# Same-engine ordering on the Vector queue around the dense node pipeline and the edge buffers of a two-layer GNN kernel

A Trainium2 kernel in raw Bass, reviewed for correctness before it was run.

## The reference

~~~python
import numpy as np
import jax
import jax.numpy as jnp
def _softmax(x, axis=-1):
    return jax.nn.softmax(x, axis=axis)
def _gelu(x):
    return jax.nn.gelu(x, approximate=True)
def _silu(x):
    return jax.nn.silu(x)
def _sigmoid(x):
    return jax.nn.sigmoid(x)
def _layernorm(x, axis=-1, eps=1e-05):
    m = jnp.mean(x, axis=axis, keepdims=True)
    v = jnp.var(x, axis=axis, keepdims=True)
    return (x - m) / jnp.sqrt(v + eps)
def _scatter_add(tgt, idx, src, axis=0):
    return tgt.at[idx].add(src)
def _segment_sum(src, seg, n):
    return jax.ops.segment_sum(src, seg, n)
kernel_name = 'mk_gnn_resnorm_d2_gnn_r64_6d0bc6'
def setup_inputs(seed: int=0):
    np.random.seed(seed)
    _w = jnp.asarray
    def _rec_inputs():
        import jax
        import jax.numpy as jnp
        _gk = jax.random.key(seed)
        x = -0.0002928 + 1 * jax.random.normal(jax.random.fold_in(_gk, 1), (100000, 64), jnp.float32)
        src = jax.random.randint(jax.random.fold_in(_gk, 2), (25000,), 0, 100000, jnp.int32)
        dst = jax.random.randint(jax.random.fold_in(_gk, 3), (25000,), 0, 100000, jnp.int32)
        _o = jnp.argsort(dst, stable=True)
        src = src[_o]
        dst = dst[_o]
        edge_attr_32 = 0.000189758 + 1.00013 * jax.random.normal(jax.random.fold_in(_gk, 11), (25000, 32), jnp.float32)
        edge_weight = jax.random.uniform(jax.random.fold_in(_gk, 13), (25000,), jnp.float32, 0.0, 0.999999)
        edge_weight_n2 = jax.random.uniform(jax.random.fold_in(_gk, 14), (25000,), jnp.float32, 0.0, 0.999999)
        return (x, src, dst, edge_attr_32, edge_weight, edge_weight_n2)
    x, src, dst, edge_attr_32, edge_weight, edge_weight_n2 = _rec_inputs()
    def _L0_gnn_setup():
        import jax, jax.numpy as jnp
        import numpy as np
        N, E, D_IN, D_OUT = (1024, 16384, 64, 64)
        EPS = 1e-08
        key = jax.random.key(seed)
        ks = jax.random.split(key, 8)
        h = jax.random.normal(ks[0], (N, D_IN), dtype=jnp.float32)
        edge_index = jax.random.randint(ks[1], (2, E), 0, N, dtype=jnp.int64 if jax.config.jax_enable_x64 else jnp.int32)
        adj_v = jax.random.uniform(ks[2], (E,), dtype=jnp.float32)
        deg_v = jax.random.uniform(ks[3], (E,), dtype=jnp.float32)
        W = jax.random.normal(ks[4], (D_IN, D_OUT), dtype=jnp.float32) / np.sqrt(D_IN)
        b = jax.random.normal(ks[5], (D_OUT,), dtype=jnp.float32) * 0.01
        deg_coeff = jnp.array([0.5, 0.0], dtype=jnp.float32)
        coeff_param = jnp.zeros((3,), dtype=jnp.float32)
        scale_param = 2.0 * jnp.ones((1,), dtype=jnp.float32)
        return {'h': h, 'edge_index': edge_index, 'adj_v': adj_v, 'deg_v': deg_v, 'W': W, 'b': b, 'deg_coeff': deg_coeff, 'coeff_param': coeff_param, 'scale_param': scale_param}
    _L0_gnn_all = _L0_gnn_setup()
    _L0_gnn_in = {k: v for k, v in _L0_gnn_all.items() if k in ('W', 'b', 'deg_coeff', 'coeff_param', 'scale_param')}
    del _L0_gnn_all
    def _L1_gnn_setup():
        import jax, jax.numpy as jnp
        import numpy as np
        N_NODES = 100000
        N_EDGES = 25000
        NODE_DIM = 64
        EDGE_DIM = 32
        HIDDEN = 64
        key = jax.random.key(seed)
        ks = jax.random.split(key, 12)
        def lin(k, out_d, in_d):
            bound = 1.0 / np.sqrt(in_d)
            kw, kb = jax.random.split(k)
            W = jax.random.uniform(kw, (out_d, in_d), jnp.float32, -bound, bound)
            b = jax.random.uniform(kb, (out_d,), jnp.float32, -bound, bound)
            return (W, b)
        x = jax.random.normal(ks[0], (N_NODES, NODE_DIM), jnp.float32)
        edge_index = jax.random.randint(ks[1], (2, N_EDGES), 0, N_NODES, jnp.int64)
        edge_feat = jax.random.normal(ks[2], (N_EDGES, EDGE_DIM), jnp.float32)
        We1, be1 = lin(ks[3], HIDDEN, NODE_DIM * 2 + EDGE_DIM)
        We2, be2 = lin(ks[4], HIDDEN, HIDDEN)
        Wn1, bn1 = lin(ks[5], HIDDEN, NODE_DIM + HIDDEN)
        Wn2, bn2 = lin(ks[6], HIDDEN, HIDDEN)
        return {'x': x, 'edge_index': edge_index, 'edge_feat': edge_feat, 'We1': We1, 'be1': be1, 'We2': We2, 'be2': be2, 'Wn1': Wn1, 'bn1': bn1, 'Wn2': Wn2, 'bn2': bn2}
    _L1_gnn_all = _L1_gnn_setup()
    _L1_gnn_in = {k: v for k, v in _L1_gnn_all.items() if k in ('We1', 'be1', 'We2', 'be2', 'Wn1', 'bn1', 'Wn2', 'bn2')}
    del _L1_gnn_all
    return {'x': x, 'src': src, 'dst': dst, 'edge_attr_32': edge_attr_32, 'edge_weight': edge_weight, 'edge_weight_n2': edge_weight_n2, 'L0_gnn_W': _L0_gnn_in['W'], 'L0_gnn_b': _L0_gnn_in['b'], 'L0_gnn_deg_coeff': _L0_gnn_in['deg_coeff'], 'L0_gnn_coeff_param': _L0_gnn_in['coeff_param'], 'L0_gnn_scale_param': _L0_gnn_in['scale_param'], 'L1_gnn_We1': _L1_gnn_in['We1'], 'L1_gnn_be1': _L1_gnn_in['be1'], 'L1_gnn_We2': _L1_gnn_in['We2'], 'L1_gnn_be2': _L1_gnn_in['be2'], 'L1_gnn_Wn1': _L1_gnn_in['Wn1'], 'L1_gnn_bn1': _L1_gnn_in['bn1'], 'L1_gnn_Wn2': _L1_gnn_in['Wn2'], 'L1_gnn_bn2': _L1_gnn_in['bn2']}
def reference(x, src, dst, edge_attr_32, edge_weight, edge_weight_n2, L0_gnn_W, L0_gnn_b, L0_gnn_deg_coeff, L0_gnn_coeff_param, L0_gnn_scale_param, L1_gnn_We1, L1_gnn_be1, L1_gnn_We2, L1_gnn_be2, L1_gnn_Wn1, L1_gnn_bn1, L1_gnn_Wn2, L1_gnn_bn2):
    import jax
    import jax.numpy as jnp
    def _L0_gnn_ref(h, edge_index, adj_v, deg_v, W, b, deg_coeff, coeff_param, scale_param):
        import jax, jax.numpy as jnp
        import numpy as np
        N, E, D_IN, D_OUT = (1024, 16384, 64, 64)
        EPS = 1e-08
        n_nodes = h.shape[0]
        Wh = h @ W + b
        row, col = (edge_index[0], edge_index[1])
        sc = jax.nn.softplus(deg_coeff[0] * deg_v + deg_coeff[1])
        Wr = Wh[row]
        Wc = Wh[col]
        dot = jnp.sum(Wr * Wc, axis=-1)
        nr = jnp.sqrt(jnp.sum(Wr * Wr, axis=-1))
        nc = jnp.sqrt(jnp.sum(Wc * Wc, axis=-1))
        sim = dot / jnp.maximum(nr * nc, EPS)
        sim_pos = jax.nn.relu(sim)
        sim_neg = -jax.nn.relu(-sim)
        no_diag = (row != col).astype(Wh.dtype)
        base = adj_v * sc * no_diag
        prop_pos = jax.ops.segment_sum((base * sim_pos)[:, None] * Wc, row, num_segments=n_nodes)
        prop_neg = jax.ops.segment_sum((base * sim_neg)[:, None] * Wc, row, num_segments=n_nodes)
        coeff = jax.nn.softmax(coeff_param)
        scale = jax.nn.softplus(scale_param)
        return scale * (coeff[0] * prop_pos + coeff[1] * prop_neg + coeff[2] * Wh)
    def _L1_gnn_ref(x, edge_index, edge_feat, We1, be1, We2, be2, Wn1, bn1, Wn2, bn2):
        import jax, jax.numpy as jnp
        import numpy as np
        N_NODES = 100000
        N_EDGES = 25000
        NODE_DIM = 64
        EDGE_DIM = 32
        HIDDEN = 64
        row, col = (edge_index[0], edge_index[1])
        m_input = jnp.concatenate([x[row], x[col], edge_feat], axis=-1)
        h = jax.nn.silu(m_input @ We1.T + be1)
        m_ij = jax.nn.silu(h @ We2.T + be2)
        agg = jax.ops.segment_sum(m_ij, row, num_segments=x.shape[0])
        h2 = jax.nn.silu(jnp.concatenate([x, agg], axis=-1) @ Wn1.T + bn1)
        return h2 @ Wn2.T + bn2
    edge_index = jnp.stack([src, dst])
    x = _layernorm(x + _L0_gnn_ref(x, edge_index, edge_weight, edge_weight_n2, L0_gnn_W, L0_gnn_b, L0_gnn_deg_coeff, L0_gnn_coeff_param, L0_gnn_scale_param), axis=-1)
    x = _layernorm(x + _L1_gnn_ref(x, edge_index, edge_attr_32, L1_gnn_We1, L1_gnn_be1, L1_gnn_We2, L1_gnn_be2, L1_gnn_Wn1, L1_gnn_bn1, L1_gnn_Wn2, L1_gnn_bn2), axis=-1)
    return x
_drawn_inputs = setup_inputs
def setup_inputs(seed=0):
    import zlib
    import numpy as np
    out = dict(_drawn_inputs(seed))
    spreads = {'L0_gnn_coeff_param': (0.0, 0.1)}
    factors = {'edge_attr_32': 8.0,
     'edge_weight': 5.346,
     'edge_weight_n2': 8.0,
     'L0_gnn_b': 7.852,
     'L0_gnn_deg_coeff': 8.0,
     'L1_gnn_We1': 8.0,
     'L1_gnn_be1': 41.218,
     'L1_gnn_We2': 8.0,
     'L1_gnn_be2': 64.0,
     'L1_gnn_bn1': 3.562}
    for name, (base, spread) in spreads.items():
        noise = np.random.default_rng([zlib.crc32(name.encode()), seed]).standard_normal(out[name].shape)
        drawn = base * np.exp(spread * noise) if base else spread * noise
        out[name] = jnp.asarray(drawn.astype(out[name].dtype))
    for name, factor in factors.items():
        out[name] = (out[name] * factor).astype(out[name].dtype)
    return out
~~~

## The kernel before

This version failed with a data race:

~~~text
RaceCondition: Single-core race (core 0)
WRITE(x1d0) without proper synchronization with prior op READ(x1d0) which is DVE instruction #180, but this WRITE is only synchronized with DVE instructions through #179.
Prior Instruction I-4547 : DVE TensorTensor out=[dt.float32@vd_set:[[512, 128], [1, 512]]] in=[dt.float32@p_o_set:[[512, 128], [1, 512]], dt.float32@x1d0_set:[[512, 128], [1, 512]]] op=AluOpType.add  update:S[vd_set]++1
Current Instruction I-4551 : DVE TensorTensor out=[dt.float32@x1d0_set:[[512, 128], [1, 512]]] in=[dt.float32@p_e_set:[[512, 128], [1, 512]], dt.float32@ry_set+8:[[24, 128], [1, 8], [0, 64]]] op=AluOpType.mult  update:S[x1d_set]++1
~~~

Parts that the change does not touch are left out, as marked.

~~~python
import concourse.bass as bass
from concourse import mybir
from contextlib import ExitStack
F32 = mybir.dt.float32
I32 = mybir.dt.int32
ALU = mybir.AluOpType
ACT = mybir.ActivationFunctionType
AXX = mybir.AxisListType.X
class Chain:
    def __init__(self, eng, sem):
        self.eng, self.sem, self.n, self.passed = eng, sem, 0, 0
    def mark(self, ins):
        ins.then_inc(self.sem, 1)
        self.n += 1
        return self.n
    def need(self, n):
        self.eng.wait_ge(self.sem, self.passed + n)
        self.eng.nop(nofuse=True)
    def step(self, ins):
        self.need(self.mark(ins))
def wait(eng, sem, value):
    if isinstance(value, int) and value <= 0:
# ... lines 23 to 25 left out
LAG = 5
# ... lines 27 to 42 left out
def gnn(nc, x, src, dst, edge_attr, edge_w, edge_w2, W, b, deg_coeff, coeff_param, scale_param,
        We1, be1, We2, be2, Wn1, bn1, Wn2, bn2, out):
    N, F = x.shape
    E, EF = edge_attr.shape
    P = 128
    T = -(-E // P)
    G = 4
    GROUPS = T // G
    assert T == GROUPS * G
    FULL = E // T
    REST = E - FULL * T
    assert FULL == P - 1
    TRASH = N
    R = 8
    CH = P * R
    HALF = GROUPS
    B_STEP = -(-(N - CH - HALF * CH) // (HALF - 1))
    B0 = N - CH - (HALF - 1) * B_STEP
    assert B0 <= HALF * CH and B_STEP <= CH
    EPS_LN, EPS_SIM = 1e-5, 1e-8
    ZR = -(-(N + P) // (GROUPS * P)) * P
    sums = nc.dram_tensor("prop_sums", [GROUPS * ZR, F], F32, kind="Internal").ap()
    aggs = nc.dram_tensor("message_sums", [GROUPS * ZR, F], F32, kind="Internal").ap()
    src_rows = nc.dram_tensor("src_rows", [1 + T, P], F32, kind="Internal").ap()
    ctx = ExitStack()
    with ctx:
        def sb(name, shape, dt=F32):
            return ctx.enter_context(nc.sbuf_tensor(name, shape, dt))
        def ps(name):
            return ctx.enter_context(nc.psum_tensor(name, [P, 512], F32))
        def sem(name):
            return ctx.enter_context(nc.semaphore(name))
# ... lines 75 to 141 left out
        NE = 2 * G
# ... lines 143 to 167 left out
        x1t_set = sem("x1t_set"); hd_ps = sem("hd_ps"); hd_set = sem("hd_set"); od_ps = sem("od_ps")
        vd_set = sem("vd_set"); sqv_set = sem("sqv_set"); var2_set = sem("var2_set")
        od_set = sem("od_set"); od_out = sem("od_out")
        a_gi = sem("a_gi"); a_xg = [sem("a_xg0"), sem("a_xg1")]
# ... lines 172 to 176 left out
        b_srcb = sem("b_srcb"); b_same = sem("b_same"); b_v = sem("b_v"); b_sq = sem("b_sq"); b_var = sem("b_var")
        b_x1 = sem("b_x1"); b_ef = sem("b_ef"); b_xt_ps = sem("b_xt_ps"); b_xt = sem("b_xt"); b_keep = sem("b_keep")
        b_h_ps = sem("b_h_ps"); b_h = sem("b_h"); b_m_ps = sem("b_m_ps"); b_m0 = sem("b_m0"); b_m = sem("b_m")
        b_sum_ps = sem("b_sum_ps"); b_sum = sem("b_sum"); b_acc = sem("b_acc"); b_chain = sem("b_chain")
# ... lines 181 to 195 left out
        N_EDGE = 8
        N_WEIGHT = 22
# ... lines 198 to 341 left out
        def _(pe):
# ... lines 343 to 378 left out
            def dense_o(d):
                wait(pe, hd_set, d + 1)
                wait(pe, vd_set, d)
                with_row(p_o, hd, n2_w[:, :], n2row8).then_inc(od_ps, 1)
            def group_sum(p, q, done):
# ... lines 384 to 420 left out
            def body_b(i, q, h):
                g, d = i - 2, i - 3 + HALF
                if live(g):
                    wait(pe, b_x1, g + 1)
                    wait(pe, hd_set, d)
                    for j in range(G):
# ... lines 427 to 481 left out
        def _(act):
            A = nc.scalar.activation
# ... lines 484 to 500 left out
                nc.scalar.copy(gi[q][:, :, :], gat_idx[:, grp(i), :]).then_inc(done, 1)
            def dense_xt(d):
                wait(act, xd_t, d + 1)
                wait(act, zd_ps, d)
                nc.scalar.copy(xdt[:, :], p_d[:, :]).then_inc(xdt_set, 1)
            def dense_sq(d):
                wait(act, zd_ps, d + 1)
                wait(act, var1_set, d)
                A(sqd[:, :], p_e[:, :], ACT.Square).then_inc(sqd_set, 1)
            def dense_x1t(d):
                wait(act, x1d_t, d + 1)
                wait(act, hd_ps, d)
                nc.scalar.copy(x1t[:, :], p_x[:, :]).then_inc(x1t_set, 1)
            def dense_silu(d):
                wait(act, hd_ps, d + 1)
                wait(act, od_ps, d)
                A(hd[:, :], p_t[:, :], ACT.Silu, bias=bn1_col[:, :]).then_inc(hd_set, 1)
            def dense_sqv(d):
                wait(act, vd_set, d + 1)
                wait(act, var2_set, d)
                A(sqv[:, :], vd[:, :], ACT.Square).then_inc(sqv_set, 1)
            def keep_sum(p, g, q, sum_ps, acc, done):
                wait(act, sum_ps, g + 1)
                wait(act, acc, (g - 1) * (16 * G))
                nc.scalar.copy(si[q][:, :], sct_idx[:, grp(g)])
                nc.scalar.copy(sm[q][:, :, :].rearrange("p g f -> p (g f)"), p[:, 0:G * F]).then_inc(done, 1)
            def body_a(i, q, h):
                if live(i):
                    wait(act, a_xt_ps, i + 1)
                    wait(act, a_wh_ps, i)
                    nc.scalar.copy(xt[:, :], p_t[:, :]).then_inc(a_xt, 1)
                    copy_gi(i + 2, q, a_gi)
                if live(i - 3):
                    dense_x1t(i - 3)
                if live(i - 1):
                    wait(act, a_wh, i)
                    wait(act, a_n2, i - 1)
                    A(sq[:, :, :], wh[:, :, :], ACT.Square).then_inc(a_sq, 1)
                if live(i - 3):
                    dense_silu(i - 3)
                    wait(act, a_idx, i - 3 + 1)
                    keep_sum(p_x, i - 3, 1 - q, a_sum_ps, a_acc, a_sum)
                if live(i - 4):
                    dense_sqv(i - 4)
                if live(i - 1):
                    dense_sq(i - 1)
                if live(i):
                    dense_xt(i)
            def body_b(i, q, h):
                g = i - 2
                if live(i - 1):
                    wait(act, b_xt_ps, i - 1)
                    nc.scalar.copy(efg[:, :], ef[:, grp(i - 1), :].rearrange("p g f -> p (g f)")).then_inc(b_ef, 1)
                if live(g):
                    wait(act, b_xt_ps, g + 1)
                    wait(act, b_h_ps, g)
                    nc.scalar.copy(xt[:, :], p_t[:, :])
                    nc.scalar.copy(eft[:, :], p_x[:, 0:P]).then_inc(b_xt, 1)
                    nc.scalar.copy(y_all[:, grp(g), 0:F], x1e[:, :, 0:F]).then_inc(b_keep, 1)
                if live(i - 3):
                    dense_x1t(i - 3 + HALF)
                    wait(act, b_m0, i - 3 + 1)
                    wait(act, b_sum_ps, i - 3)
                    A(msg[:, :, :], prod[:, :, :], ACT.Silu).then_inc(b_m, 1)
                if live(g):
                    wait(act, b_h_ps, g + 1)
                    wait(act, b_m_ps, g)
                    A(ht[:, :], p_w[0:F, :], ACT.Silu, bias=be1_col[:, :]).then_inc(b_h, 1)
                if live(i - 3):
                    dense_silu(i - 3 + HALF)
                if live(i - 4):
                    dense_sqv(i - 4 + HALF)
                if live(i):
                    wait(act, b_v, i + 1)
                    wait(act, b_var, i)
                    A(sq[:, :, :], wh[:, :, :], ACT.Square).then_inc(b_sq, 1)
                    copy_gi(i + 2, q, b_gi)
                if live(i - 1):
                    dense_sq(i - 1 + HALF)
                if live(i):
                    dense_xt(i + HALF)
                if live(i - 3):
                    keep_sum(p_s, i - 3, 1 - q, b_sum_ps, b_acc, b_sum)
            def body_c(i, q, h):
                if live(i):
                    wait(act, c_xt_ps, i - 1)
                    nc.scalar.copy(xg[q][:, :, 0:F], y_all[:, grp(i), 0:F]).then_inc(c_x1, 1)
                if live(i - 1):
                    wait(act, c_v, i)
                    wait(act, c_var, i - 1)
                    A(sq[:, :, 0:F], wh[:, :, 0:F], ACT.Square).then_inc(c_sq, 1)
                if live(i):
                    wait(act, c_xt_ps, i + 1)
                    wait(act, c_h_ps, i)
                    nc.scalar.copy(xt[:, :], p_t[:, :]).then_inc(c_xt, 1)
                    wait(act, c_h_ps, i + 1)
                    wait(act, c_o_ps, i)
                    A(ht[:, :], p_w[0:F, :], ACT.Silu, bias=bn1_col[0:F, :]).then_inc(c_h, 1)
                    copy_gi(i + 2, q, c_gi)
            def first_gi(done):
                copy_gi(0, 0, done)
                copy_gi(1, 1, done)
            act.wait_ge(idx_set, 1)
            first_gi(a_gi)
            over_groups(act, GROUPS, body_a)
            act.wait_ge(a_acc, 16 * T)
            first_gi(b_gi)
            over_groups(act, GROUPS, body_b)
            act.wait_ge(b_acc, 16 * T)
            first_gi(c_gi)
            over_groups(act, GROUPS, body_c)
        @block.vector
        def _(dve):
            V = nc.vector
            TT, TS, STT = V.tensor_tensor, V.tensor_scalar, V.scalar_tensor_tensor
            V.memset(src_i[96:P, :], N + P - 1)
            V.memset(dst_i[96:P, :], 0)
            V.memset(ew[96:P, :], 0.0)
            V.memset(ew2[96:P, :], 0.0).then_inc(pads_set, 1)
            V.memset(ef[96:P, :, :], 0.0).then_inc(zero_set, 1)
            V.memset(zero[:, :], 0.0)
            V.memset(stage, 0.0).then_inc(zero_set, 1)
            ch = Chain(dve, dve_chain)
            ch.step(V.memset(wh_w[:, :], 0.0))
            ch.step(V.memset(z_w[:, :], 0.0))
            ch.step(V.memset(wc_w[:, :], 0.0))
            ch.step(V.memset(n2_w[:, :], 0.0))
            dve.wait_ge(consts_set, 1)
            dve.wait_ge(edges_in, 16 * N_EDGE)
            V.tensor_copy(src_f[:, :], src_i[:, :]).then_inc(src_f_set, 1)
            dve.wait_ge(src_f_set, 1)
            ch.step(V.tensor_copy(dst_f[:, :], dst_i[:, :]))
            V.memset(gat_idx[:, T:T + 2 * G, :], 0)
            TS(gat_idx[:, 0:T, 0], src_f[:, :], float(N - 1), None, ALU.min)
            TS(gat_idx[:, 0:T, 1], dst_f[:, :], float(N - 1), None, ALU.min).then_inc(idx_set, 1)
            ch.step(TS(off_trash[:, :], src_f[:, :], lane[:, :], None, ALU.subtract))
            dve.wait_ge(params_in, 48)
            ch.step(TS(ew2[:, :], ew2[:, :], par[:, 4:5], par[:, 5:6], ALU.mult, ALU.add))
            ch.step(TS(tmp_b[:, :], ew2[:, :], -1.0, None, ALU.mult))
            ch.step(TT(tmp_a[:, :], ew2[:, :], tmp_b[:, :], ALU.min))
            ch.step(V.tensor_reduce(pe_[:, 4:5], par[:, 0:3], AXX, ALU.max))
            ch.step(TS(pe_[:, 0:3], par[:, 0:3], pe_[:, 4:5], None, ALU.subtract))
            ch.step(TS(pe_[:, 5:6], par[:, 3:4], -1.0, None, ALU.mult))
            TT(pe_[:, 3:4], pe_[:, 5:6], par[:, 3:4], ALU.min).then_inc(exp_in, 1)
            dve.wait_ge(exps, 2)
            ch.step(STT(tmp_b[:, :], ew2[:, :], 0.0, tmp_a[:, :], ALU.max, ALU.add))
            ch.step(TT(base[:, :], tmp_b[:, :], ew[:, :], ALU.mult))
            ch.step(TT(tmp_b[:, :], src_f[:, :], dst_f[:, :], ALU.not_equal))
            ch.step(TT(base[:, :], base[:, :], tmp_b[:, :], ALU.mult))
            ch.step(STT(pe_[:, 6:7], par[:, 3:4], 0.0, pe_[:, 3:4], ALU.max, ALU.add))
            ch.step(V.tensor_reduce(pe_[:, 5:6], pe_[:, 0:3], AXX, ALU.add))
            ch.step(V.reciprocal(pe_[:, 7:8], pe_[:, 5:6]))
            ch.step(TS(cs[:, :], pe_[:, 0:3], pe_[:, 7:8], pe_[:, 6:7], ALU.mult, ALU.mult))
            dve.wait_ge(weights_in, 16 * (N_WEIGHT - 3))
            def centre(to, of, mean):
                ch.step(V.tensor_reduce(mean, of, AXX, ALU.add))
                ch.step(TS(mean, mean, 1.0 / F, None, ALU.mult))
                ch.step(TS(to, of, mean, None, ALU.subtract))
            centre(w2c[:, :], w2x[:, :], wmean[:, :])
            centre(brow_c[:, :], brow[:, :], rmean[:, 0:1])
            centre(bn2_c[:, :], bn2_row[:, :], rmean[:, 1:2])
            ch.step(TS(zrow[:, :], brow_c[:, :], cs[:, 2:3], None, ALU.mult))
            for r in range(R):
                V.tensor_copy(zrow8[:, r, :], zrow[0:1, :])
                ch.step(V.tensor_copy(n2row8[:, r, :], bn2_c[0:1, :]))
            ch.step(TT(w2z[:, :], ident[:, 0:F], ident[:, F:P], ALU.add))
            ch.step(TS(w2z[:, :], w2z[:, :], -1.0 / F, None, ALU.add))
            ch.step(STT(w2z[:, :], w2c[:, :], cs[:, 2:3], w2z[:, :], ALU.mult, ALU.add))
            for lo, hi in ((0, F), (F, P)):
                V.tensor_copy(wh_w[lo:hi, lo:hi], w2x[lo:hi, :])
                ch.step(V.tensor_copy(z_w[lo:hi, lo:hi], w2z[lo:hi, :]))
            ch.step(V.tensor_copy(wc_w[F:P, :], w2c[F:P, :]))
            dve.wait_ge(wt_set, 1)
            for lo, hi in ((0, F), (F, P)):
                centre(n2_w[lo:hi, lo:hi], wt[lo:hi, 8, lo:hi], rmean[lo:hi, 2:3])
            V.tensor_copy(rmean[:, 2:3], rmean[:, 1:2]).then_inc(weights_set, 1)
            dve.wait_ge(weights_set, 2)
            dve.wait_ge(ef_in, 32)
            def r8(a):
                return a[:, :].rearrange("p (r f) -> p r f", f=F)
            V1, V2 = slice(NE, NE + R), slice(NE + R, NE + 2 * R)
            def bc(a, n):
                return a.unsqueeze(2).to_broadcast([P, a.shape[1], n])
            def rsqrt_step(ch, k):
                if k:
                    ch.need(ch.root)
                y, v, w = ry[:, :], rv[:, :], rw[:, :]
                if k == 0:
                    ins = TS(w.bitcast(I32), v.bitcast(I32), 1, None, ALU.logical_shift_right)
                elif k == 1:
                    ins = TS(y.bitcast(I32), w.bitcast(I32), -1.0, float(0x5F3759DF), ALU.mult, ALU.add)
                elif k % 3 == 2:
                    ins = TT(w, y, y, ALU.mult)
                elif k % 3 == 0:
                    ins = STT(w, w, -0.5, v, ALU.mult, ALU.mult)
                else:
                    ins = STT(y, w, 1.5, y, ALU.add, ALU.mult)
                ch.root = ch.mark(ins)
            ROOT_STEPS = 11
            def dense_x1(d, q):
                TT(r8(x1d[q]), r8(p_e), bc(ry[:, V1], F), ALU.mult).then_inc(x1d_set, 1)
            def dense_out(d):
                wait(dve, od_out, d * 16)
                TT(r8(od), r8(vd), bc(ry[:, V2], F), ALU.mult).then_inc(od_set, 1)
            def dense_v(d, q):
                wait(dve, od_ps, d + 1)
                wait(dve, od_set, d)
                TT(vd[:, :], p_o[:, :], x1d[q][:, :], ALU.add).then_inc(vd_set, 1)
            def dense_var1(d):
                wait(dve, sqd_set, d + 1)
                V.tensor_reduce(raw[:, V1], r8(sqd), AXX, ALU.add).then_inc(var1_set, 1)
            def dense_var2(d):
                wait(dve, sqv_set, d + 1)
                V.tensor_reduce(raw[:, V2], r8(sqv), AXX, ALU.add).then_inc(var2_set, 1)
            def same_src(i, q, srcb_in, done):
                wait(dve, srcb_in, i * 16 + 16)
                TT(same[q][:, :, :], srcb[:, :, :], src_f[:, grp(i)].unsqueeze(2).to_broadcast([P, G, P]),
                   ALU.is_equal).then_inc(done, 1)
            def halves(a):
                return a[:, :, :].rearrange("p g (h f) -> p (g h) f", f=F)
            def variances(ch, cols):
                return ch.mark(TS(rv[:, cols], raw[:, cols], 1.0 / F, EPS_LN, ALU.mult, ALU.add))
            ch = Chain(dve, a_chain)
            ch.step(V.memset(raw[:, :], 1.0))
            ch.step(V.memset(rv[:, :], 1.0))
            def body_a(i, q, h):
                roots = live(i - 2) or live(i - 5)
                new, old = live(i - 1), live(i - 2)
                def root(k):
                    if roots:
                        rsqrt_step(ch, k)
                if roots:
                    wait(dve, var1_set, min_int(i - 1, GROUPS))
                    wait(dve, var2_set, i - 4)
                    ch.need(variances(ch, slice(NE, NE + 2 * R)))
                root(0)
                if old:
                    wait(dve, a_sum_ps, i - 3)
                    same_src(i - 2, q, a_srcb, a_same)
                root(1)
                if new:
                    wait(dve, a_wh_ps, i)
                    wait(dve, a_sq, i - 1)
                    TT(halves(wh), r8(p_w), brow[:, :].unsqueeze(1).to_broadcast([P, R, F]), ALU.add).then_inc(a_wh, 1)
                root(2)
                if old:
                    wait(dve, a_same, i - 1)
                    t = ch.mark(TT(before[:, :, :], same[q][:, :, :],
                                   lower[:, :].unsqueeze(1).to_broadcast([P, G, P]), ALU.mult))
                root(3)
                if new:
                    ch.mark(TT(whc[1 - q][:, :, :], p_s[:, 0:G * F].rearrange("p (g f) -> p g f", f=F),
                               brow_c[:, :].unsqueeze(1).to_broadcast([P, G, F]), ALU.add))
                root(4)
                if new:
                    TT(y_all[:, grp(i - 1), :].rearrange("p g (h f) -> p (g h) f", f=F), r8(p_z),
                       zrow[:, :].unsqueeze(1).to_broadcast([P, R, F]), ALU.add).then_inc(a_y, 1)
                root(5)
                if old:
                    ch.need(t)
                    t = ch.mark(V.tensor_reduce(cnt[:, :], before[:, :, :], AXX, ALU.add))
                root(6)
                if new:
                    wait(dve, a_wh, i)
                    tp = ch.mark(TT(prod[:, :, :], wh[:, :, 0:F], wh[:, :, F:2 * F], ALU.mult))
                if old:
                    ch.need(t)
                    t = ch.mark(TS(cnt[:, :], cnt[:, :], 0.0, None, ALU.is_equal))
                root(7)
                if new:
                    ch.need(tp)
                    ch.mark(V.tensor_reduce(dot[1 - q][:, :], prod[:, :, :], AXX, ALU.add))
                if old:
                    ch.need(t)
                    t = ch.mark(TT(cnt[:, :], cnt[:, :], off_trash[:, grp(i - 2)], ALU.mult))
                root(8)
                if new:
                    wait(dve, a_sq, i)
                    V.tensor_reduce(n2[:, :, :].rearrange("p g h -> p (g h)"), halves(sq), AXX, ALU.add).then_inc(a_n2, 1)
                root(9)
                if old:
                    ch.need(t)
                    TS(sct_idx[:, grp(i - 2)], cnt[:, :], lane[:, :], None, ALU.add).then_inc(a_idx, 1)
                root(10)
                if roots:
                    ch.need(ch.root)
                if old:
                    t = ch.mark(TT(dot[q][:, :], dot[q][:, :], ry[:, 0:G], ALU.mult))
                if live(i - 5):
                    dense_out(i - 5)
                if old:
                    ch.need(t)
                    ch.mark(TS(sc1[:, :], dot[q][:, :], 0.0, cs[:, 0:1], ALU.max, ALU.mult))
                    t = ch.mark(TS(sc2[:, :], dot[q][:, :], 0.0, cs[:, 1:2], ALU.min, ALU.mult))
                if live(i - 4):
                    dense_v(i - 4, q)
                if old:
                    ch.need(t)
                    t = ch.mark(TT(sc1[:, :], sc1[:, :], sc2[:, :], ALU.add))
                    dense_x1(i - 2, q)
                    ch.need(t)
                    t = ch.mark(TT(sc1[:, :], sc1[:, :], base[:, grp(i - 2)], ALU.mult))
                if new:
                    wait(dve, a_n2, i)
                    tn = ch.mark(TT(nn[:, :], n2[:, :, 0], n2[:, :, 1], ALU.mult))
                if old:
                    ch.need(t)
                    wait(dve, a_sum_ps, i - 2)
                    TT(msg[:, :, :], whc[q][:, :, :], bc(sc1[:, :], F), ALU.mult).then_inc(a_msg, 1)
                if new:
                    ch.need(tn)
                    tn = ch.mark(TS(rv[:, 0:G], nn[:, :], EPS_SIM ** 2, None, ALU.max))
                if live(i - 4):
                    dense_var2(i - 4)
                if new:
                    dense_var1(i - 1)
                    ch.need(tn)
            over_groups(dve, GROUPS, body_a, ch, A_STEPS)
            dve.wait_ge(a_sum_ps, GROUPS)
            ch = Chain(dve, b_chain)
            def body_b(i, q, h):
                roots = live(i - 1) or live(i - 5)
                def root(k):
                    if roots:
                        rsqrt_step(ch, k)
                if roots:
                    wait(dve, b_var, min_int(i, GROUPS))
                    wait(dve, var1_set, min_int(i - 1, GROUPS) + HALF)
                    wait(dve, var2_set, i - 4 + HALF)
                    ch.need(variances(ch, slice(0, NE + 2 * R)))
                root(0)
                if live(i - 3):
                    wait(dve, b_sum_ps, i - 4)
                    same_src(i - 3, 1 - q, b_srcb, b_same)
                root(1)
                if live(i - 3):
                    wait(dve, b_m_ps, i - 3 + 1)
                    wait(dve, b_m, i - 3)
                    TT(prod[:, :, :], p_z[:, 0:G * F].rearrange("p (g f) -> p g f", f=F),
                       be2_row[:, :].unsqueeze(1).to_broadcast([P, G, F]), ALU.add).then_inc(b_m0, 1)
                for k in range(2, ROOT_STEPS):
                    root(k)
                if roots:
                    ch.need(ch.root)
                if live(i - 1):
                    wait(dve, b_keep, i - 1)
                    wait(dve, b_xt_ps, i - 1)
                    TT(halves(x1e), halves(wh), bc(ry[:, 0:NE], F), ALU.mult).then_inc(b_x1, 1)
                if live(i - 5):
                    dense_out(i - 5 + HALF)
                if live(i - 4):
                    dense_v(i - 4 + HALF, q)
                if live(i - 2):
                    dense_x1(i - 2 + HALF, q)
                if live(i):
                    wait(dve, b_pg[q], (h + 1) * (32 * G))
                    TT(wh[:, :, :], y_all[:, grp(i), :], xg[q][:, :, :], ALU.add).then_inc(b_v, 1)
                if live(i - 4):
                    dense_var2(i - 4 + HALF)
                if live(i):
                    wait(dve, b_sq, i + 1)
                    V.tensor_reduce(raw[:, 0:NE], halves(sq), AXX, ALU.add).then_inc(b_var, 1)
                if live(i - 1):
                    dense_var1(i - 1 + HALF)
            over_groups(dve, GROUPS, body_b, ch, B_STEPS)
            dve.wait_ge(b_acc, 16 * T)
            ch = Chain(dve, c_chain)
            def body_c(i, q, h):
                if live(i - 1):
                    wait(dve, c_o_ps, i)
                    ch.step(TT(prod[:, :, :], p_z[:, 0:G * F].rearrange("p (g f) -> p g f", f=F),
                               bn2_c[:, :].unsqueeze(1).to_broadcast([P, G, F]), ALU.add))
                    TT(wh[:, :, 0:F], prod[:, :, :], y_all[:, grp(i - 1), 0:F], ALU.add).then_inc(c_v, 1)
                    wait(dve, c_srcb, i * 16)
                    TT(same[0][:, :, :], srcb[:, :, :], src_f[:, grp(i - 1)].unsqueeze(2).to_broadcast([P, G, P]),
                       ALU.is_equal).then_inc(c_eq, 1)
                    wait(dve, c_sq, i)
                    V.tensor_reduce(raw[:, 0:G], sq[:, :, 0:F], AXX, ALU.add).then_inc(c_var, 1)
                    wait(dve, c_var, i)
                    ch.need(variances(ch, slice(0, NE)))
                    rsqrt_step(ch, 0)
                    t = ch.mark(V.tensor_reduce(cnt[:, :], same[0][:, :, :], AXX, ALU.add))
                    rsqrt_step(ch, 1)
                    ch.need(t)
                    t = ch.mark(TS(cnt[:, :], cnt[:, :], 0.0, float(N), ALU.is_gt, ALU.mult))
                    rsqrt_step(ch, 2)
                    ch.need(t)
                    for done in c_sct:
                        wait(dve, done, (i - 2) * (8 * G))
                    TT(si[1 - q][:, :], cnt[:, :], sct_idx[:, grp(i - 1)], ALU.max).then_inc(c_idx, 1)
                    for k in range(3, ROOT_STEPS):
                        rsqrt_step(ch, k)
                    ch.need(ch.root)
                    TT(sm[1 - q][:, :, :], wh[:, :, 0:F], bc(ry[:, 0:G], F), ALU.mult).then_inc(c_out, 1)
            over_groups(dve, GROUPS, body_c, ch, C_STEPS)
_INS = ['x', 'src', 'dst', 'edge_attr_32', 'edge_weight', 'edge_weight_n2', 'L0_gnn_W', 'L0_gnn_b',
        'L0_gnn_deg_coeff', 'L0_gnn_coeff_param', 'L0_gnn_scale_param', 'L1_gnn_We1', 'L1_gnn_be1', 'L1_gnn_We2',
        'L1_gnn_be2', 'L1_gnn_Wn1', 'L1_gnn_bn1', 'L1_gnn_Wn2', 'L1_gnn_bn2']
_OUTS = [((100000, 64), 'float32')]
A_STEPS, B_STEPS, C_STEPS = 52, 24, 30
def kernel(**inputs):
    import numpy as _np
    import concourse.bacc as _bacc
    from concourse import mybir as _mybir
    from concourse.bass_utils import run_bass_kernel_spmd as _run
    nc = _bacc.Bacc("TRN2", target_bir_lowering=False, num_devices=1)
    arrays, args = {}, []
    for name in _INS:
        a = _np.ascontiguousarray(inputs[name])
        arrays[f"in_{name}_dram"] = a
        args.append(nc.dram_tensor(f"in_{name}_dram", a.shape, _mybir.dt.from_np(a.dtype), kind="ExternalInput").ap())
    for i, (shape, dtype) in enumerate(_OUTS):
        dt = _mybir.dt.from_np(_np.dtype(dtype))
        args.append(nc.dram_tensor(f"out_{i}_dram", shape, dt, kind="ExternalOutput").ap())
    gnn(nc, *args)
    r = _run(nc, [arrays], core_ids=[0])
    return r.results[0]["out_0_dram"]
~~~

## The change

The kernel overlaps edge work in groups of 512 edges with a dense pass over all nodes, written in raw Bass with hand-placed semaphores. The race detector refused a Vector write of `x1d[q]` that was not ordered behind the Vector read of the same buffer two chunks earlier. This version makes `dense_x1` wait on `vd_set` before it overwrites its half of `x1d`. It also makes the message phase wait on `b_x1` before it overwrites `wh`, so both reuses are ordered by the semaphore of the instruction that reads the old contents.

~~~diff
--- before.py
+++ after.py
@@ -697,8 +697,9 @@
                     ins = STT(y, w, 1.5, y, ALU.add, ALU.mult)
                 ch.root = ch.mark(ins)
             ROOT_STEPS = 11
             def dense_x1(d, q):
+                wait(dve, vd_set, d - 1)
                 TT(r8(x1d[q]), r8(p_e), bc(ry[:, V1], F), ALU.mult).then_inc(x1d_set, 1)
             def dense_out(d):
                 wait(dve, od_out, d * 16)
                 TT(r8(od), r8(vd), bc(ry[:, V2], F), ALU.mult).then_inc(od_set, 1)
@@ -853,8 +854,9 @@
                 if live(i - 2):
                     dense_x1(i - 2 + HALF, q)
                 if live(i):
                     wait(dve, b_pg[q], (h + 1) * (32 * G))
+                    wait(dve, b_x1, i)
                     TT(wh[:, :, :], y_all[:, grp(i), :], xg[q][:, :, :], ALU.add).then_inc(b_v, 1)
                 if live(i - 4):
                     dense_var2(i - 4 + HALF)
                 if live(i):
~~~

## The check

The check is the build for the chip, then a run in the instruction-level simulator with its race detector on. The run must end, and the outputs must be finite and agree with the reference within bounds. The ways it can end:

A. it passes
B. a data race: two accesses to the same memory (SBUF, PSUM or DRAM) that nothing orders, a PSUM bank conflict among them
C. a semaphore race: a wait that different increments can meet, or an increment or clear that is not ordered with a wait and can change what the wait sees
D. deadlock or hang: instructions wait on each other for ever, whether the build finds the cycle, the simulator stops, or the run times out
E. NaN or inf turns up in an output or on the way
F. wrong values: finite, but they differ from the reference by more than the check allows
G. a read of memory that was never written or still holds another tile's data, or an access out of bounds
H. the build refuses the kernel: no space, an operand or instruction that the hardware rules do not allow, or a check of the builder such as low-precision accumulation
I. the chip stops the program with an error

## The review, before the run

Sizes: E = 25000 gives T = 196, G = 4, GROUPS = HALF = 49. That number is odd, so the parity of `x1d` flips between phases. Part of the PE, Pool and sync code is not shown.

**`x1d`, phase A.** At trip i, `dense_v(i-4, q)` reads `x1d[q]` and raises `vd_set` to i-3. `dense_x1(i-2, q)` then waits for `d - 1` = i-3, which is exactly that read. The first nonzero wait is at i = 4 (value 1), the trip that failed before. For d = 0 and 1 the value is at most 0, and the `wait` helper tests for that. The last is i = 50: value 47, set by `dense_v(46)` in the same trip. The PE read of the older chunk is covered because `dense_v` waits for `od_ps`, which follows x1d, x1t, hd and od.

**`x1d`, phase boundary.** This is the awkward spot. `dense_v(48)` at i = 52 reads `x1d[0]`. Phase B at i = 2 writes `x1d[0]` for d = 49 and waits only for 48, one short. The gap is closed elsewhere: `dense_var2(48)` waits for `sqv_set` 49, and `dense_sqv(48)` waits for `vd_set` 49. Trip 53 also waits for `var2_set` 49. Within phase B the wait is i-3+HALF, and `dense_v(i-4+HALF)` supplies it.

**`wh`, phase B.** The `x1e` product reads `wh` and raises `b_x1` to i, and the new `wait(dve, b_x1, i)` follows it. The ScalarE read of the previous group was already awaited through `b_sq`. Trip 0 waits for 0.

**Deadlock.** Both new waits are met by earlier instructions of the same queue in the same trip, so they add no cycle.

**Chain counts.** No marks were added. Body A has 1+11+5+9 = 26 marks, so 52 per pair; B has 12, so 24; C has 15, so 30. These match `A_STEPS, B_STEPS, C_STEPS`.

**Other Vector reuses after trip 4, where the earlier run stopped:**
- Trip-to-trip: each trip with roots waits for `var1_set` or `var2_set`. That covers the last instruction of the previous trip, including epilogue trips 50 to 53 in A and B (in trip 1 of B the `b_var` wait does), so `ry`, `rv`, `rw`, `cnt`, `sc1` and, in A, `prod` are safe.
- `vd`: `dense_out(i-5)` reads it, then `dense_v` waits for `od_set` i-4. `dense_sqv` of the old chunk is behind `var2_set`.
- `od`: `od_out` at d*16 covers the outgoing DMA; only one is in flight.
- `raw`: variances are read before the root chain, and all rewrites come after `ch.need(ch.root)`.
- `same`, `msg`: `a_sum_ps` or `b_sum_ps` waits cover the PE readers.
- `x1e`: `b_keep` and `b_xt_ps` at i-1 cover both readers.
- Phase C: `ch.step` on `prod` orders the previous `sm` read of `wh` before `wh` is written.

**ScalarE and PSUM.** `xt`, `hd`, `x1t`, `sqd`, `sqv`, `ht` and `msg` each wait for their consumer. `p_e` is read by `dense_sq` and `dense_x1`; for one chunk the second follows `var1_set`, which follows the first, so within a chunk the two engines do not meet on that bank.

**Numerics.** Three Newton steps follow the bit-trick seed, and variances use centred values. `dense_out` uses the root of the `raw[:, V2]` written one trip earlier, so chunk and scale agree. Columns not yet produced hold 1.0. The change does not alter arithmetic.

**Least trust.** The unseen PE body of phase B deserves the least trust. It shares `p_t` and `p_x` between edge transposes and the dense chain, and the earlier run never reached it. The visible line `wait(pe, hd_set, d)` is right for `p_t`: it waits for the silu of d-1. The matching `p_x` waits cannot be read here.

A 60%, B 20%, C 3%, D 6%, E 1%, F 6%, G 2%, H 1%, I 1%.

Forecast: A.

## The result

The version passed the check.

## Why

**The race of the earlier run, counted out.** The tool names Vector instruction #180 as the read and says that the write was ordered only "through #179". Counting only Vector data instructions, with waits and nops left out, setup ends at 75, including the two memsets that open phase A.

Trip 0 of `body_a` adds none, trip 1 adds 9, and trips 2 and 3 add 34 each, which makes 152. In trip 4, `sc2` is the 27th and so #179. The next, `dense_v(0, 0)`, is #180.

Before the change, the last wait ahead of `dense_x1(2, 0)` was `ch.need(t)` for `sc2`. It lay one instruction short of the read of `x1d[0]`.

**What orders `x1d` now.** `dense_x1` begins with `wait(dve, vd_set, d - 1)`. In phase A d = i-2, so the value is i-3, which `dense_v(i-4, q)` reaches in the same trip. That is the instruction that read this buffer.

The number leaves no slack. With `d - 2` the wait would already have been met by trip i-1, and the reported race would remain. With `d` the increment needed would come from `dense_v` of trip i+1. That instruction stands later in the same queue, so the wait in trip i would never end. Calling `dense_x1` before `dense_v` would hang in the same way.

**The phase boundary.** Phase B counts its trips from 0 again, and HALF is 49, an odd number, so a chunk's parity picks the other half of `x1d`. `dense_v(48, 0)` reads `x1d[0]` in trip 52 of phase A. Trip 2 of phase B writes `x1d[0]` for d = 49 and waits only for 48.

The missing step comes from `wait(dve, sqv_set, d + 1)` in `dense_var2(48)`. `dense_sqv(48)` raises `sqv_set` to 49, and it first waits for `vd_set` at 49.

**`wh` in phase B.** The product into `x1e` reads `wh`, and the addition that loads the next group writes it later in the same trip. `wait(dve, b_x1, i)` asks for the i-th product, which is that read.

By the detector's "through #179", a wait on one Vector instruction covers the earlier ones too. On that reading the new wait matters most in trips 1 to 3. From trip 4 on, `dense_x1` waits for a `dense_v` issued after the product. In trips 1 to 3 no other wait in the Vector code names a Vector instruction at or after the product. Without the line a second race is to be expected at trip 1; that is not run.

**Counts.** Both waits use semaphores that already existed, so no chain gained a mark. The bodies still hold 26, 12 and 15 marks, and `A_STEPS, B_STEPS, C_STEPS = 52, 24, 30` is twice each. A repair with an extra `ch.mark` would have made these constants wrong.

**What the evidence does not settle.** The pass shows that the unprinted Tensor, Pool and sync code agrees with these counts, but not by which lines. No run with only one of the two waits is shown. The margin of the output error is not shown either.

## On a chip

A simulator pass does not show that the hand-placed waits hold under the chip's timing, and no chip run is shown. The Trainium skill, "VectorE: DVE Perf Modes", reports stale values on trn2 when one Vector instruction reads what the one before it wrote with no semaphore between them. It reports no such measurement for a write after a read, so whether the chip would have shown the earlier race is open.

## The review in hindsight

The forecast was right. The deciding step was to put numbers to the new wait: "`dense_x1(i-2, q)` then waits for `d - 1` = i-3, which is exactly that read." It then tested the place where the formula falls short, "waits only for 48, one short", and closed it with `sqv_set` rather than stopping at the doubt. Counting 26, 12 and 15 chain marks closed the other likely way to break the kernel.

Two details are loose. "Both new waits are met by earlier instructions of the same queue in the same trip" is not true of `vd_set` in trips 2 and 3 of phase B. Those wait for 48 and 49, which phase A supplies; the conclusion stands.

It also called trip 4 "the trip that failed before" without a count. Counting the Vector instructions gives #180 and confirms it.

The review did not say in which trips the wait on `b_x1` is the only protection that the printed code shows. Its main doubt, the Tensor code of phase B, rested on lines that are left out.

## What to carry to other kernels

In raw Bass, a write over a buffer that the same engine has just read needs a wait that covers the reading instruction, or an explicit drain; the race detector refused one that fell a single instruction short. For such a wait, compute the value that the reader reaches and check that its increment stands earlier in the same queue: one less can leave the race, and one more can hang. Check the formula again where a phase ends and an odd number of groups shifts the buffer parity. After one such report, look for the same pattern in later phases, which the stopped run never reached.
